# A change to a kernel

A Trainium2 kernel in raw Bass. Each change is traced through the code before it is run; then its result is given, and at the end why.

## The inputs

From the reference program:

~~~python
kernel_name = 'mk_gnn_resnorm_d2_gnn_r64_12c019'
_drawn_inputs = setup_inputs
def setup_inputs(seed: int=0):
    np.random.seed(seed)
    _w = jnp.asarray
    def _rec_inputs():
        import jax
        import jax.numpy as jnp
        _gk = jax.random.key(seed)
        x = 7.22e-05 + 1 * jax.random.normal(jax.random.fold_in(_gk, 1), (100000, 64), jnp.float32)
        src = jax.random.randint(jax.random.fold_in(_gk, 2), (50000,), 0, 100000, jnp.int32)
        dst = jnp.minimum((100000 * jax.random.uniform(jax.random.fold_in(_gk, 3), (50000,)) ** 2.0).astype(jnp.int32), 99999)
        _o = jnp.argsort(dst, stable=True)
        src = src[_o]
        dst = dst[_o]
        return (x, src, dst)
    x, src, dst = _rec_inputs()
    def _L0_gnn_setup():
        import jax, jax.numpy as jnp
        import numpy as np
        N = 2048
        IN_DIM = 64
        OUT_DIM = 64
        K = 6
        E = N * K
        key = jax.random.key(seed)
        k1, k2, k3, k4 = jax.random.split(key, 4)
        x = jax.random.normal(k1, (N, IN_DIM), dtype=jnp.float32)
        W = jax.random.normal(k2, (2 * IN_DIM, OUT_DIM), dtype=jnp.float32) / np.sqrt(2 * IN_DIM)
        b = jax.random.normal(k3, (OUT_DIM,), dtype=jnp.float32) * 0.01
        tgt = jnp.repeat(jnp.arange(N, dtype=jnp.int32), K)
        src = jax.random.randint(k4, (E,), 0, N, dtype=jnp.int32)
        edge_index = jnp.stack([tgt, src], axis=0)
        return {'x': x, 'W': W, 'b': b, 'edge_index': edge_index}
    _L0_gnn_all = _L0_gnn_setup()
    _L0_gnn_in = {k: v for k, v in _L0_gnn_all.items() if k in ('W', 'b')}
    del _L0_gnn_all
    def _L1_gnn_setup():
        import jax, jax.numpy as jnp
        import numpy as np
        N_NODES = 100000
        N_EDGES = 25000
        N_CHANNELS = 64
        HIDDEN_DIM = 32
        POLY_DEGREE = 5
        DEG_CLAMP = 1000000.0
        key = jax.random.key(seed)
        k1, k2, k3, k4, k5, k6 = jax.random.split(key, 6)
        x = jax.random.normal(k1, (N_NODES, N_CHANNELS), dtype=jnp.float32)
        edge_index = jax.random.randint(k2, (2, N_EDGES), 0, N_NODES, dtype=jnp.int32)
        fan1 = N_CHANNELS + 4
        W1 = jax.random.uniform(k3, (HIDDEN_DIM, fan1), jnp.float32, -1.0, 1.0) / np.sqrt(fan1)
        b1 = jax.random.uniform(k4, (HIDDEN_DIM,), jnp.float32, -1.0, 1.0) / np.sqrt(fan1)
        W2 = jax.random.uniform(k5, (POLY_DEGREE + 1, HIDDEN_DIM), jnp.float32, -1.0, 1.0) / np.sqrt(HIDDEN_DIM)
        b2 = jax.random.uniform(k6, (POLY_DEGREE + 1,), jnp.float32, -1.0, 1.0) / np.sqrt(HIDDEN_DIM)
        return {'x': x, 'edge_index': edge_index, 'W1': W1, 'b1': b1, 'W2': W2, 'b2': b2}
    _L1_gnn_all = _L1_gnn_setup()
    _L1_gnn_in = {k: v for k, v in _L1_gnn_all.items() if k in ('W1', 'b1', 'W2', 'b2')}
    del _L1_gnn_all
    return {'x': x, 'src': src, 'dst': dst, 'L0_gnn_W': _L0_gnn_in['W'], 'L0_gnn_b': _L0_gnn_in['b'], 'L1_gnn_W1': _L1_gnn_in['W1'], 'L1_gnn_b1': _L1_gnn_in['b1'], 'L1_gnn_W2': _L1_gnn_in['W2'], 'L1_gnn_b2': _L1_gnn_in['b2']}
def setup_inputs(seed=0):
    import zlib
    import numpy as np
    out = dict(_drawn_inputs(seed))
    spreads = {}
    factors = {'L0_gnn_b': 8.0}
    for name, (base, spread) in spreads.items():
        noise = np.random.default_rng([zlib.crc32(name.encode()), seed]).standard_normal(out[name].shape)
        drawn = base * np.exp(spread * noise) if base else spread * noise
        out[name] = jnp.asarray(drawn.astype(out[name].dtype))
    for name, factor in factors.items():
        out[name] = (out[name] * factor).astype(out[name].dtype)
    return out
~~~

## The kernel

This version passes the check below. Parts that the changes do not touch are left out, as marked.

~~~python
from contextlib import ExitStack, contextmanager
import concourse.bass as bass
from concourse import mybir
FP32, FP16, BF16 = mybir.dt.float32, mybir.dt.float16, mybir.dt.bfloat16
I32, U32, U8 = mybir.dt.int32, mybir.dt.uint32, mybir.dt.uint8
ALU = mybir.AluOpType
ACT = mybir.ActivationFunctionType
AX = mybir.AxisListType
ds = bass.ds
P = 128
N = 100000
C = 64
# ... lines 13 to 16 left out
NEG = -1e30
ROUND = 12582912.0
FAR = float(1 << 20)
# ... lines 20 to 23 left out
BANK = 512
ET = 392
EB = ET // 4
EARLY = 3
GT = 4
GPOS = GT * P
NG = 100
NT = NG * GT
NPOS = NG * GPOS
assert E + 2 * GPOS <= NPOS
BLK = 4
ZERO_ROW = NPOS
REC = 408 * P
REC_W = 17
FILLS = 50
FILL_W = N * C // P // FILLS
EXT = C + 2
KN = 10
# ... lines 42 to 47 left out
def semaphores(nc):
    held = []
    def sem(name):
        held.append(nc.alloc_semaphore(name))
        return held[-1]
    yield sem
    nc.clear_and_free_semaphores(held)
    nc.all_engine_barrier()
class Names:
    pass
class Chain:
    def __init__(self, eng, sem):
        self.eng, self.sem, self.n = eng, sem, 0
    def __call__(self, instruction):
        instruction.then_inc(self.sem, 1)
        self.n += 1
        self.eng.wait_ge(self.sem, self.n)
def settle(eng, k, *values):
    for v in values:
        eng.lower_val(v)
    eng.wait_ge(k.begun, 1)
    return values
def node_dma(eng, sem, dst, src):
    for a, b in zip(SPLIT, SPLIT[1:]):
        eng.dma_start(dst(a, b), src(a, b)).then_inc(sem, 16)
def build(nc, x, src, dst, W0, b0, W1, b1, W2, b2, out):
    def dram(name, shape, dt):
        return nc.dram_tensor(name, shape, dt).ap()
    d = Names()
    d.x, d.src, d.dst, d.out = x, src, dst, out
    d.W0, d.b0, d.W1, d.b1, d.W2, d.b2 = W0, b0, W1, b1, W2, b2
# ... lines 79 to 85 stand in the diff
    d.tab = [dram(f"tab{t}", [NPOS + P, C], FP32) for t in range(2)]
    with ExitStack() as keep:
        def sb(name, shape, dt=FP32):
            return keep.enter_context(nc.sbuf_tensor(name, shape, dt))
        k = Names()
        k.ident, k.upper, k.ones = sb("ident", [P, P]), sb("upper", [P, P]), sb("ones", [P, P])
# ... lines 92 to 107 stand in the diff
                mixing(nc, d, k, scope)
            with nc.sbuf_tensor("Xd", [P, NT, C], FP32) as Xd:
                k.Xd = Xd
                edge_pass(nc, d, k, "H5", gather=d.x1, store=d.tab[0], coef=5)
# ... lines 112 to 117 left out
def count_and_place(nc, d, k):
    with ExitStack() as scope:
        def sb(name, shape, dt=FP32):
            return scope.enter_context(nc.sbuf_tensor(name, shape, dt))
        sem = scope.enter_context(semaphores(nc))
# ... lines 123 to 125 left out
        pen = sb("pen", [P, BLK * P])
        mask = sb("mask", [P, GPOS])
        part = sb("part", [P, 2])
        fill = sb("fill", [P, FILL_W])
        edge_x = sb("edge_x", [P, EB, EARLY, C])
        x_at = sb("x_at", [P, ET + 8], U32)
# ... lines 132 to 137 stand in the diff
        const_ready, ids_ready, ids_blank = sem("const_ready"), sem("ids_ready"), sem("ids_blank")
# ... lines 139 to 144 stand in the diff
              nc.psum_tensor("tr_ps", [P, 4, BANK], FP32) as tr_ps, nc.Block() as block):
            @block.gpsimd
# ... lines 147 to 152 stand in the diff
                pool.memset(xpad[:, C + 1:C + 2], float(ZERO_ROW)).then_inc(init, 1)
                link(pool.memset(k.ident[:], 0.0))
                link(pool.affine_select(out=k.ident[:], in_=k.ident[:], compare_op=ALU.not_equal, fill=1.0,
                                        base=0, pattern=[[-1, P]], channel_multiplier=1))
# ... lines 157 to 159 left out
                link(pool.memset(mask[:], 1.0))
                link(pool.affine_select(out=mask[:], in_=mask[:], compare_op=ALU.is_gt, fill=0.0,
                                        base=GPOS - P, pattern=[[-1, GPOS]], channel_multiplier=1))
                pool.iota(part[:], [[-1, 2]], base=0, channel_multiplier=-2, allow_small_or_imprecise_dtypes=True)
# ... lines 164 to 169 stand in the diff
                dve.memset(ids[:], -1).then_inc(ids_blank, 1)
                link(dve.memset(rec0[:], 0.0))
                dve.memset(rec0[:, :, C:EXT], float(N)).then_inc(init, 1)
                dve.memset(x_at[:, ET:], 0)
                dve.wait_ge(ids_ready, 16 * 10)
                link(dve.tensor_copy(rows[:], ids[:]))
                link(dve.tensor_scalar(hirow[:], rows[:, 0], -(NR - 1) / 2, 1.0 / NR, ALU.add, ALU.mult))
                dve.tensor_scalar(hirow[:], hirow[:], ROUND, ROUND, ALU.add, ALU.subtract).then_inc(rows_ready, 1)
# ... lines 178 to 186 left out
                dve.tensor_scalar(pen[:], pen[:], 1.0, None, ALU.add).then_inc(keys_ready, 1)
            @block.tensor
            def _(pe):
                pe.wait_ge(const_ready, 1)
                pe.wait_ge(rows_ready, 1)
                for which in range(2):
                    for b in range(BLK):
                        last = pe.transpose(tr_ps[:, which, b * P:(b + 1) * P], rows[:, which, b, :], k.ident[:])
                    last.then_inc(tr_done, 1)
            @block.sync
            def _(sp):
                sp.wait_ge(ids_blank, 1)
                full = E // P
                for which, v in enumerate((d.src, d.dst)):
# ... lines 201 to 206 left out
                    sp.dma_start(ids[full - t:full - t + 1, which, BLK - 1, 0:E - full * P],
                                 v[full * P:E].unsqueeze(0)).then_inc(ids_ready, 16)
# ... lines 209 to 214 left out
                sp.wait_ge(rows_stored, 2 * BLK * 16)
        n_fills = 16 * (3 + FILLS)
        oh_ready, oh_used, far_done, dst_ready = (
            [sem(f"{nm}{s}") for s in range(2)] for nm in ("oh_ready", "oh_used", "far_done", "dst_ready"))
        zero_ready, counted, cch = sem("zero_ready"), sem("counted"), sem("cch")
        pref_in, pref_out = sem("pref_in"), sem("pref_out")
        at_ready, gathered, kept = ([sem(f"{nm}{s}") for s in range(2)] for nm in ("at_ready_x", "gathered_x", "kept_x"))
        with ExitStack() as inner:
            isb = lambda name, shape, dt=FP32: inner.enter_context(nc.sbuf_tensor(name, shape, dt))
# ... lines 224 to 229 left out
            at = isb("at_x", [P, 2, EARLY], U32)
# ... lines 231 to 237 left out
            block = inner.enter_context(nc.Block())
            @block.vector
            def _(dve):
# ... lines 241 to 287 left out
            def _(pool):
                with pool.Fori(0, EB // 2) as i:
                    for s in range(2):
                        again, before = settle(pool, k, i + 1, i)
                        pool.wait_ge(at_ready[s], again)
                        pool.wait_ge(kept[s], before)
                        for j in range(EARLY):
                            pool.indirect_dma_start(
                                out=rows_x[:, s, j, :], out_offset=None, in_=d.x,
                                in_offset=bass.IndirectOffsetOnAxis(ap=at[:, s, j:j + 1], axis=0),
                            ).then_inc(gathered[s], 16)
            @block.scalar
            def _(act):
                def fetch(i, s):
                    act.wait_ge(gathered[s], i * (16 * EARLY))
                    act.activation(at[:, s], x_at[:, ds(i * 8 + s * 4, EARLY)], ACT.Copy).then_inc(at_ready[s], 1)
                def dst_rows(i, u):
                    act.wait_ge(dst_ready[u], i)
                    for j in range(4):
                        last = act.activation(far[:, u, j], k.iota[:, 0:NROW], ACT.Abs, scale=-1.0,
                                              bias=hi[:, 1, ds(i * 2 + u + j * EB, 1)])
                    last.then_inc(far_done[u], 1)
                    act.wait_ge(far_done[u], i + 1)
                    act.wait_ge(oh_used[u], i)
                    act.activation(ohd[:, u], far[:, u], ACT.Relu, bias=1.0, scale=-1.0).then_inc(dst_ready[u], 1)
# ... lines 313 to 321 stand in the diff
                with act.Fori(0, EB // 2) as i:
                    for s in range(2):
                        dst_rows(i, s)
                        fetch(i + 1, s)
                        act.activation(edge_x[:, ds(i * 2 + s, 1)].rearrange("p a j c -> p (a j) c"), rows_x[:, s],
# ... lines 327 to 332 stand in the diff
                for w in range(3):
                    for h in range(2):
                        pe.matmul(cps[w][:, h, 0:NR], zero[:, 0:NP], zero[:, 0:NR], start=True, stop=True)
                with pe.Fori(0, EB // 2) as i:
# ... lines 337 to 350 left out
                pe.matmul(offps[:, 2:4], k.ones[0:NP, 0:NP], tot[:], start=True, stop=True).then_inc(pref_out, 1)
        two = lambda name: [sem(f"{name}{s}") for s in range(2)]
        rows_in, rows_used, dist_done, hiT_ready = two("rows_in"), two("rows_used"), two("dist_done"), two("hiT_ready")
        onehots, added, table_ready = two("onehots"), two("added"), two("table_ready")
        pos_ready = two("pos_ready")
        got, got_read = [sem(f"got{j}") for j in range(4)], [sem(f"got_read{j}") for j in range(4)]
        rec_ready, scattered, based = two("rec_ready"), two("scattered"), two("based")
        seeded, high_ready, low_left = sem("seeded"), two("high_ready"), two("low_left")
        late_at_ready, late_done = two("late_at_ready"), two("late_done")
        with ExitStack() as inner:
            isb = lambda name, shape, dt=FP32: inner.enter_context(nc.sbuf_tensor(name, shape, dt))
# ... lines 362 to 371 left out
            at, rank, base = isb("at", [P, 2, 4]), isb("rank", [P, 2, 4]), isb("base", [P, 2, 4])
            pos = isb("pos", [P, 2, 4], U32)
            rec = isb("rec_sb", [P, 2, 4, EXT])
            tps = [inner.enter_context(nc.psum_tensor(f"tps{s}", [NP, 2, BANK], FP32)) for s in range(2)]
            gps = [inner.enter_context(nc.psum_tensor(f"gps{j}", [P, BANK], FP32)) for j in range(4)]
            block = inner.enter_context(nc.Block())
            LAST = EB // 2 - 1
            @block.sync
            def _(sp):
                parts = d.node_max.rearrange("r f -> (r f)").rearrange("(p w) -> p w", p=P)
                sp.wait_ge(init, 4)
                for c in range(EB // 2, FILLS):
                    sp.dma_start(parts[:, c * FILL_W:(c + 1) * FILL_W], fill[:]).then_inc(fills, 16)
                with sp.Fori(0, EB // 2) as i:
                    sp.dma_start(parts[:, ds(i * FILL_W, FILL_W)], fill[:]).then_inc(fills, 16)
                    for s in range(2):
                        before, twice = settle(sp, k, i, i * 2)
                        sp.wait_ge(rows_used[s], before)
                        sp.wait_ge(dist_done[s], twice)
                        for to, of in ((hibc, d.hi_rows), (srcbc, d.src_rows)):
                            sp.dma_start(to[:, s], of[ds(i * GPOS + s * (ET // 2 * P), GPOS)].partition_broadcast(P)
                                         ).then_inc(rows_in[s], 16)
                sp.wait_ge(fills, n_fills)
            @block.vector
            def _(dve):
                def prepare(i, s):
                    dve.wait_ge(rows_in[s], i * 32 + 32)
                    for j in range(4):
                        t, n = ds(i * 4 + s * (ET // 2) + j, 1), (j + 1) * P
                        last = dve.scalar_tensor_tensor(eq[:, j, 0:n], srcbc[:, s, 0:n], recs[:, t, 1],
                                                        mask[:, GPOS - n:GPOS], ALU.is_equal, ALU.mult,
                                                        accum_out=rank[:, s, j:j + 1])
                    last.then_inc(rows_used[s], 1)
                    dve.wait_ge(added[s], i)
                    for j in range(4):
                        t = ds(i * 4 + s * (ET // 2) + j, 1)
                        dve.tensor_scalar(ohp[:, s, j], k.iota[:, 0:NROW], hi[:, 0, t], None, ALU.is_equal)
                        last = dve.tensor_scalar(ohc[:, s, j], k.iota[:], lo[:, 0, t], None, ALU.is_equal)
                    last.then_inc(onehots[s], 1)
                    dve.wait_ge(rows_used[s], i + 1)
                    dve.wait_ge(pos_ready[s], i)
                    dve.tensor_tensor(base[:, s], rank[:, s], pen[:, ds(i * 4 + s * (ET // 2), 4)], ALU.add
                                      ).then_inc(based[s], 1)
# ... lines 415 to 436 left out
            def _(pe):
# ... lines 438 to 470 left out
            def _(act):
                def rows(i, s):
                    act.wait_ge(rows_in[s], i * 32 + 32)
# ... lines 474 to 479 left out
                    act.activation(hiT[:, s], dist[:], ACT.Relu, bias=1.0, scale=-1.0).then_inc(hiT_ready[s], 1)
# ... lines 481 to 492 left out
                def high(s, batches):
                    act.wait_ge(added[s], batches)
                    act.activation(table[:, s, 0], tps[s][:, :, 0:NR], ACT.Copy).then_inc(high_ready[s], 1)
                def low(s, batches):
                    act.wait_ge(low_left[s], batches + 1)
                    act.activation(table[:, s, 1], tps[s][:, :, 0:NR], ACT.Copy).then_inc(table_ready[s], 1)
# ... lines 499 to 512 left out
                high(1, LAST)
                records(LAST, 0)
                rows(LAST, 1)
                low(1, LAST)
                high(0, LAST + 1)
# ... lines 518 to 524 stand in the diff
                        in_offset=bass.IndirectOffsetOnAxis(ap=late_at[:, s], axis=0),
                    ).then_inc(late_done[s], 16)
                for s in range(2):
                    pool.wait_ge(late_at_ready[s], 1)
                    gather(s)
                with pool.Fori(0, EB // 2) as i:
                    for s in range(2):
                        again, twice = settle(pool, k, i + 1, i + 2)
                        pool.wait_ge(pos_ready[s], again)
                        pool.wait_ge(rec_ready[s], again)
                        for j in range(4):
                            pool.indirect_dma_start(
                                out=d.rec, out_offset=bass.IndirectOffsetOnAxis(ap=pos[:, s, j:j + 1], axis=0),
                                in_=rec[:, s, j, :], in_offset=None, bounds_check=REC - 1, oob_is_err=False,
                            ).then_inc(scattered[s], 16)
                        settle(pool, k)
                        pool.wait_ge(late_at_ready[s], twice)
                        gather(s)
# ... lines 543 to 632 stand in the diff
    with ExitStack() as scope:
        def sb(nm, shape, dt=FP32):
            return scope.enter_context(nc.sbuf_tensor(f"{nm}_{name}", shape, dt))
        def ps(nm, shape):
            return [scope.enter_context(nc.psum_tensor(f"{nm}{s}_{name}", shape, FP32)) for s in range(2)]
        sem = scope.enter_context(semaphores(nc))
        def two(nm):
            return [sem(f"{nm}{s}_{name}") for s in range(2)]
        at = sb("at", [P, 2, GT], U32)
        to = sb("to", [P, 2, GT], U32) if scatter is not None else None
        rows = sb("rows", [P, 2, GT, width])
        own = sb("own", [P, 2, GT, C]) if not project and not first else None
# ... lines 645 to 659 stand in the diff
        away = two("away")
        begun, ich = (sem(f"{nm}_{name}") for nm in ("begun", "ich"))
        at_table = k.dst_at if first else k.last_at
        LAST = NG // 2 - 1
        block = scope.enter_context(nc.Block())
# ... lines 665 to 667 left out
        def _(pool):
            def gather_group(i, s):
                again, = settle(pool, k, i + 1)
                pool.wait_ge(at_ready[s], again)
                pool.wait_ge(z_ready[s], i)
                for j in range(GT):
# ... lines 674 to 676 left out
                    ).then_inc(gathered[s], 16)
            def scatter_group(i, s):
                again, = settle(pool, k, i + 1)
                pool.wait_ge(back_ready[s], again)
# ... lines 681 to 702 left out
            if scatter is not None:
                for s in range(2):
                    pool.wait_ge(away[s], NG // 2 * GT * 16)
        @block.sync
        def _(sp):
            if project:
                sp.wait_ge(zeros_set, 1)
                parts = d.node_sum.rearrange("r f -> (r f)").rearrange("(p w) -> p w", p=P)
                with sp.Fori(0, NG // 2) as i:
                    sp.dma_start(parts[:, ds(i * FILL_W, FILL_W)], zeros[:]).then_inc(fills, 16)
                    sp.dma_start(d.tab[1][ds(i * (2 * GPOS), 2 * GPOS), :].rearrange("(p r) f -> p (r f)", p=P),
                                 zeros[:, 0:2 * GPOS * C // P]).then_inc(fills, 16)
# ... lines 715 to 722 stand in the diff
                with sp.Fori(0, n) as i:
                    for s in range(2):
                        sp.wait_ge(back_ready[s], i + 1)
                        sp.dma_start(store[ds(i * (2 * GPOS) + s * GPOS, GPOS), :].rearrange("(j p) f -> p j f", p=P),
# ... lines 727 to 730 left out
        @block.scalar
        def _(act):
            def fetch(i, s):
                act.wait_ge(gathered[s], i * (GT * 16))
# ... lines 735 to 769 stand in the diff
            n = rounds(act)
            for s in range(2):
                fetch(0, s)
            with act.Fori(0, n) as i:
                prepare(i, 0)
# ... lines 775 to 777 left out
                fetch(i + 1, 1)
                give_back(i, 1)
        @block.vector
        def _(dve):
# ... lines 782 to 796 stand in the diff
                        dve.tensor_tensor(k.w[:, tiles], last_D, last_D, ALU.mult)
                        for j in range(GT):
                            D = rows[:, s, j, C:C + 1]
                            dve.tensor_scalar(k.Xd[:, ds(i * (2 * GT) + s * GT + j, 1), :].rearrange("p a c -> p (a c)"),
                                              rows[:, s, j, 0:C], D, None, ALU.mult)
# ... lines 802 to 804 left out
                    elif not project:
                        dve.wait_ge(own_ready[s], i + 1)
                        for j in range(GT):
                            last = dve.scalar_tensor_tensor(z[:, s, j], rows[:, s, j],
                                                            k.w[:, ds(i * (2 * GT) + s * GT + j, 1)],
                                                            own[:, s, j], ALU.mult, ALU.add)
                        last.then_inc(z_ready[s], 1)
                    dve.wait_ge((vT_done if project else zT_done)[s], i + 1)
# ... lines 813 to 830 stand in the diff
                else:
# ... lines 832 to 838 stand in the diff
                pe.wait_ge(scanned[s], i)
                pe.matmul(vT[s][:], k.Wb[:], xT[:, s], start=True, stop=True).then_inc(vT_done[s], 1)
            def turn_back(i, s):
                again, = settle(pe, k, i + 1)
                pe.wait_ge(scanned[s], again)
# ... lines 844 to 848 left out
            if project:
                pe.wait_ge(begun, 1)
                turn(0, 0)
                product(0, 0)
# ... lines 853 to 863 stand in the diff
                for s in range(2):
                    turn(i, s)
                    turn_back(i, s)
def node_pass(nc, d, k, scope, layer):
    def sb(nm, shape, dt=FP32):
        return scope.enter_context(nc.sbuf_tensor(f"{nm}_n{layer}", shape, dt))
    def ps(nm, shape):
        return scope.enter_context(nc.psum_tensor(f"{nm}_n{layer}", shape, FP32))
# ... lines 872 to 877 left out
        sb(nm, [NP, NBUF, KN]) for nm in ("total", "mean", "ssq", "std", "rstd", "rsq"))
# ... lines 879 to 881 left out
    if not layer:
        xT = sb("xT", [P, 2, KN // 2, P])
        xTp = ps("xTp", [P, KN // 2, P])
        ap = [ps(f"ap{s}", [NP, KN, C]) for s in range(2)]
        k.sums_ps = ps("sums", [1, BANK])
        zero = sb("zero", [P, BANK], BF16)
    with ExitStack() as sems:
        sem = sems.enter_context(semaphores(nc))
        (loaded, pre_done, y_done, sum_done, mean_done, cent_done, sq_done, ssq_done, std_done, rstd_done, rsq_done,
         res_done, side, stored, xT_done, xT_ready, a_done, summed) = (
            [sem(f"{nm}{s}_n{layer}") for s in range(NBUF)] for nm in (
                "loaded", "pre_done", "y_done", "sum_done", "mean_done", "cent_done", "sq_done", "ssq_done", "std_done",
                "rstd_done", "rsq_done", "res_done", "side", "stored", "xT_done", "xT_ready", "a_done", "summed"))
        zeroed = sem(f"zeroed_n{layer}")
        sum2_done = [sem(f"sum2_done{s}_n{layer}") for s in range(NBUF)]
        block = sems.enter_context(nc.Block())
# ... lines 898 to 914 left out
        def before(i, s, n, sems):
# ... lines 916 to 920 left out
        def wait_before(eng, i, s, n, sems):
            found = before(i, s, n, sems)
# ... lines 923 to 925 left out
        def _(sp):
            def load(i, s):
                cols = columns(i, s)
                sp.wait_ge(y_done[s], i)
                if not layer:
                    sp.wait_ge(xT_done[s], i)
                node_dma(sp, loaded[s], lambda a, b: xin[a:b, s], lambda a, b: table[a:b, cols, :])
                node_dma(sp, loaded[s], lambda a, b: agg[a:b, s], lambda a, b: edges[a:b, cols, :])
            def store(i, s):
                cols = columns(i, s)
                sp.wait_ge(res_done[s], i + 1)
                if not layer:
                    sp.wait_ge(side[s], i + 1)
                node_dma(sp, stored[s], lambda a, b: target[a:b, cols, :], lambda a, b: res[a:b, s])
            staggered(sp, (0, load), (4, store))
            for s in range(NBUF):
                sp.wait_ge(stored[s], NCH // NBUF * 32)
        @block.gpsimd
        def _(pool):
            def centre(i, s):
                pool.wait_ge(mean_done[s], i + 1)
                pool.wait_ge(res_done[s], i)
                pool.wait_ge(sq_done[s], i)
                pool.tensor_tensor(cent[:, s], y[:, s], bc(mean[:, s], C), ALU.subtract).then_inc(cent_done[s], 1)
            def scale(i, s):
                pool.wait_ge(cent_done[s], i + 1)
                pool.wait_ge(rstd_done[s], i + 1)
                pool.wait_ge(stored[s], i * 32)
                if not layer:
                    pool.wait_ge(summed[s], i)
                pool.tensor_tensor(res[:, s, :, 0:C], cent[:, s], bc(rstd[:, s], C), ALU.mult).then_inc(res_done[s], 1)
            staggered(pool, (2, scale), (0, centre))
        @block.scalar
        def _(act):
# ... lines 960 to 981 left out
        def _(dve):
# ... lines 983 to 1031 left out
        if not layer:
            @block.tensor
            def _(pe):
# ... lines 1035 to 1043 left out
                def product(i, s):
                    pe.wait_ge(xT_ready[s], i + 1)
                    wait_before(pe, i, s, 2, pre_done)
                    for j in range(KN // 2):
                        last = pe.matmul(ap[s % 2][:, 2 * j:2 * j + 2, :], xT[:, s % 2, j, 0:NP], k.Wd[:],
                                         start=True, stop=True)
                    last.then_inc(a_done[s], 1)
                def sums(i, s):
# ... lines 1052 to 1058 left out
def mixing(nc, d, k, scope):
    def sb(nm, shape):
        return scope.enter_context(nc.sbuf_tensor(nm, shape, FP32))
# ... lines 1062 to 1066 left out
    with ExitStack() as own:
        sem = own.enter_context(semaphores(nc))
        w_in, vch, to_pe, of_pe, to_act, of_act = (sem(x) for x in ("c_w_in", "c_vch", "c_to_pe", "c_of_pe", "c_to_act", "c_of_act"))
        cps = own.enter_context(nc.psum_tensor("c_ps", [P, BANK], FP32))
        block = own.enter_context(nc.Block())
        total = float(N * C)
        @block.sync
        def _(sp):
            sp.dma_start(w1[:], d.W1).then_inc(w_in, 16)
            sp.dma_start(b1[:], d.b1.unsqueeze(1)).then_inc(w_in, 16)
            sp.dma_start(b2[:], d.b2.unsqueeze(0)).then_inc(w_in, 16)
            with nc.allow_non_contiguous_dma(reason="192 weights, turned"):
                sp.dma_start(w2[:], d.W2.rearrange("k h -> h k")).then_inc(w_in, 16)
# ... lines 1080 to 1114 left out
        def _(act):
            act.wait_ge(to_act, 1)
            act.activation(feat[:, C + 1:C + 2], tiny[:, 3:4], ACT.Sqrt).then_inc(of_act, 1)
            act.wait_ge(to_act, 2)
            act.activation(cf[:, 0:NCOEF], lg[:, 0:NCOEF], ACT.Exp).then_inc(of_act, 1)
        @block.tensor
        def _(pe):
            pe.wait_ge(to_pe, 1)
            pe.matmul(cps[0:1, 0:1], qs[:], k.ones[0:NP, 0:1], start=True, stop=True).then_inc(of_pe, 1)
            pe.wait_ge(to_pe, 2)
            pe.matmul(cps[0:HID, 0:F], k.ones[0:1, 0:HID], feat[:], start=True, stop=True).then_inc(of_pe, 1)
            pe.wait_ge(to_pe, 3)
            pe.wait_ge(w_in, 64)
            pe.matmul(cps[0:1, 0:NCOEF], h[:, 1:2], w2[:], start=True, stop=True).then_inc(of_pe, 1)
            pe.wait_ge(to_pe, 4)
            pe.matmul(cps[:, 0:8], k.ones[0:1, 0:P], cf[:], start=True, stop=True).then_inc(of_pe, 1)
# ... lines 1131 to 1146 left out
~~~

## The check

Each version is built for the chip and then run in the instruction-level simulator with its race detector on. The run must end, and the outputs must be finite and agree with the reference within bounds. A version can fail by a data race, a semaphore race, a deadlock, NaN or inf, wrong values, a read of memory that it has not written, or a refusal by the build. The simulator fills memory that was never written with NaN and refuses most reads of bytes that still belong to an earlier tile. The race detector takes semaphore waits and drains, with what follows from them, as order. Queue order serves between TensorE's matmuls and transposes, except in the row-tile case below; on another engine it does not order a compute instruction's write after an earlier compute instruction's read, whatever the distance. It also counts as data races, when nothing orders them, two engines on one PSUM bank and 32-partition quadrant, reads included; two matmuls from different row tiles of one tiling mode into one bank and quadrant; and two Pool instructions in which different Q7 cores both read or both write the same 16 partitions, the cores being counted from each operand's start partition. A wait on an engine's compute instruction covers its earlier compute instructions. Most reads of SBUF or PSUM bytes last written under another tensor's name are refused, padding included.

## Change 1, to the kernel above

~~~diff
--- before.py
+++ after.py
@@ -79,7 +79,6 @@
     d.src_rows = dram("src_rows", [ET * P], FP32)
     d.hi_rows = dram("hi_rows", [ET * P], FP32)
     d.rec = dram("rec", [REC, EXT], FP32)
-    d.marks = dram("marks", [BLK * P * P], U8)
     d.node_max = dram("node_max", [N, C], FP32)
     d.node_sum = dram("node_sum", [N, C], FP32)
     d.x1 = dram("x1", [N + 1, EXT], FP32)
@@ -92,16 +91,14 @@
         k.iota = sb("iota", [P, NR], FP16)
         k.D, k.last, k.qsum = sb("D", [NP, NC]), sb("last", [NP, NC]), sb("qsum", [NP, NC])
         ahead = 2 * GT
-        k.dst_at = sb("dst_at", [P, BLK * P + ahead], U32)
-        k.to = sb("to", [P, BLK * P], U32)
+        k.dst_at, k.to = sb("dst_at", [P, NT + ahead], U32), sb("to", [P, NT], U32)
         k.last_at, k.w = sb("last_at", [P, NT + ahead], U32), sb("w", [P, NT])
         k.coef, k.eps, k.rounds = sb("coef", [P, 8]), sb("eps", [P, 1]), sb("rounds", [1, 1], I32)
-        k.Wd, k.Wb = sb("Wd", [P, P]), sb("Wb", [C + 1, C])
+        k.Wd, k.Wb = sb("Wd", [P, P]), sb("Wb", [EXT + 1, 2 * C])
         k.begun = nc.alloc_semaphore("begun")
         count_and_place(nc, d, k)
         with nc.sbuf_tensor("cont", [C, NPOS], U8) as cont:
             k.cont = cont
-            read_records(nc, d, k)
             edge_pass(nc, d, k, "M", stream=d.rec, scatter=d.node_max)
             with ExitStack() as scope:
                 node_pass(nc, d, k, scope, 0)
@@ -132,6 +129,7 @@
         rec0 = sb("rec0", [P, REC_W, EXT])
         zrow = sb("zrow", [P, C])
         xpad = sb("xpad", [1, EXT])
+        wa, wb = sb("wa", [P, C]), sb("wb", [P, C])
         start = sb("start", [NP, 2, NC])
         init = sem("init")
         fills, rec_filled = sem("fills"), sem("rec_filled")
@@ -139,6 +137,7 @@
         rows_ready, rows_stored = sem("rows_ready"), sem("rows_stored")
         tr_done, tr_free, keys_ready = sem("tr_done"), sem("tr_free"), sem("keys_ready")
         vch, pch = sem("vch"), sem("pch")
+        weights_in, blank_Wb = sem("weights_in"), sem("blank_Wb")
         with (nc.sbuf_tensor("ids", [P, 2, BLK, P], I32) as ids,
               nc.sbuf_tensor("id_rows", [P, 2, BLK, P], FP32) as rows,
               nc.sbuf_tensor("hirow", [P, BLK, P], FP32) as hirow,
@@ -147,6 +146,7 @@
             def _(pool):
                 pool.sem_inc(k.begun, 1)
                 link = Chain(pool, pch)
+                pool.memset(k.Wb[:], 0.0).then_inc(blank_Wb, 1)
                 pool.memset(fill[:], NEG).then_inc(init, 1)
                 pool.memset(zrow[:], 0.0).then_inc(init, 1)
                 link(pool.memset(xpad[:], 0.0))
@@ -164,6 +164,22 @@
                 pool.iota(k.iota[:], [[1, NR]], base=0, channel_multiplier=0, allow_small_or_imprecise_dtypes=True)
                 pool.memset(k.eps[:], EPS)
                 pool.memset(k.ones[:], 1.0).then_inc(const_ready, 1)
+                link(pool.memset(k.Wd[:], 0.0))
+                pool.wait_ge(weights_in, 7 * 16)
+                for h in range(2):
+                    a, b = h * C, (h + 1) * C
+                    link(pool.tensor_tensor(k.Wd[a:b, a:b], wa[a:b, :], wb[a:b, :], ALU.subtract))
+            @block.scalar
+            def _(act):
+                for h in range(2):
+                    act.dma_start(wa[h * C:(h + 1) * C, :], d.W0[0:C, :]).then_inc(weights_in, 16)
+                    act.dma_start(wb[h * C:(h + 1) * C, :], d.W0[C:2 * C, :]).then_inc(weights_in, 16)
+                act.wait_ge(blank_Wb, 1)
+                act.dma_start(k.Wb[0:C, 0:C], d.W0[C:2 * C, :]).then_inc(weights_in, 16)
+                act.dma_start(k.Wb[EXT:EXT + 1, 0:C], d.b0.unsqueeze(0)).then_inc(weights_in, 16)
+                act.wait_ge(const_ready, 1)
+                act.dma_start(k.Wb[EXT - 1:EXT, C:2 * C], k.ones[0:1, 0:C]).then_inc(weights_in, 16)
+                act.wait_ge(weights_in, 7 * 16)
             @block.vector
             def _(dve):
                 link = Chain(dve, vch)
@@ -313,9 +329,6 @@
                 for s in range(2):
                     fetch(0, s)
                 act.wait_ge(init, 4)
-                act.dma_start(d.rec.rearrange("(p a r) f -> p a (r f)", p=P, r=REC_W),
-                              rec0[:].rearrange("p r f -> p (r f)").unsqueeze(1).to_broadcast(
-                                  [P, REC // P // REC_W, REC_W * EXT])).then_inc(rec_filled, 16)
                 act.dma_start(d.x1[N:N + 1, :], xpad[:]).then_inc(fills, 16)
                 for tab in d.tab:
                     act.dma_start(tab[NPOS:NPOS + P, :], zrow[:]).then_inc(fills, 16)
@@ -327,6 +340,15 @@
                                        ACT.Copy).then_inc(kept[s], 1)
                 act.wait_ge(pref_in, 2)
                 act.activation(k.D[:], k.D[:], ACT.Sqrt).then_inc(pref_out, 1)
+            @block.sync
+            def _(sp):
+                parts = d.rec.rearrange("(p a r) f -> p a (r f)", p=P, r=REC_W)
+                sp.wait_ge(init, 4)
+                with sp.Fori(0, REC // P // REC_W) as c:
+                    done, = settle(sp, k, c)
+                    sp.wait_ge(kept[0], done)
+                    sp.dma_start(parts[:, ds(c, 1), :], rec0[:].rearrange("p r f -> p (r f)").unsqueeze(1)
+                                 ).then_inc(rec_filled, 16)
             @block.tensor
             def _(pe):
                 pe.wait_ge(zero_ready, 1)
@@ -518,7 +540,7 @@
                 records(LAST, 1)
             @block.gpsimd
             def _(pool):
-                pool.wait_ge(rec_filled, 16)
+                pool.wait_ge(rec_filled, REC // P // REC_W * 16)
                 def gather(s):
                     pool.indirect_dma_start(
                         out=late_x[:, s, :], out_offset=None, in_=d.x,
@@ -543,90 +565,6 @@
                 for s in range(2):
                     pool.wait_ge(scattered[s], EB // 2 * 64)
                     pool.wait_ge(late_done[s], (EB // 2 + 1) * 16)
-def read_records(nc, d, k):
-    with ExitStack() as scope:
-        def sb(name, shape, dt=FP32):
-            return scope.enter_context(nc.sbuf_tensor(name, shape, dt))
-        sem = scope.enter_context(semaphores(nc))
-        raw = sb("raw", [P, 2, P, EXT])
-        ids = sb("ids3", [P, BLK, P + 2, 2])
-        same = sb("same", [P, BLK, P], U8)
-        val = sb("val", [P, 2, BLK, P])
-        tmp = sb("tmp", [P, BLK, P])
-        ps = [scope.enter_context(nc.psum_tensor(f"idx_ps{w}", [P, BANK], FP32)) for w in range(2)]
-        loaded, taken, edges_in = [sem(f"loaded{s}") for s in range(2)], sem("taken"), sem("edges_in")
-        blank, marked, stored, bcast = sem("blank"), sem("marked"), sem("stored"), sem("bcast")
-        vch, tr_in, tr_out = sem("vch3"), sem("tr_in3"), sem("tr_out3")
-        wa, wb = sb("wa", [P, C]), sb("wb", [P, C])
-        weights_in, pch = sem("weights_in"), sem("pch3")
-        block = scope.enter_context(nc.Block())
-        @block.sync
-        def _(sp):
-            sp.wait_ge(blank, 1)
-            tiles = d.rec[1:1 + NPOS, :].rearrange("(t p) f -> t p f", p=P)
-            with nc.allow_non_contiguous_dma(reason="two ids for each tile"):
-                for b in range(BLK):
-                    n = min(P, NT - b * P)
-                    for end, at in ((0, b * P * P), (P + 1, b * P * P + P + 1)):
-                        v = d.rec[at:at + n * P, C:EXT].rearrange("(t p) f -> t p f", p=P)
-                        sp.dma_start(ids[0:n, b, end, :], v[:, 0, :]).then_inc(edges_in, 16)
-            for b in range(BLK):
-                n = min(P, NT - b * P)
-                if b >= 2:
-                    sp.wait_ge(taken, b - 1)
-                sp.dma_start(raw[0:n, b % 2], tiles[b * P:b * P + n]).then_inc(loaded[b % 2], 16)
-            sp.wait_ge(marked, 1)
-            sp.dma_start(d.marks.rearrange("(b t p) -> t b p", t=P, p=P), same[:]).then_inc(stored, 16)
-            sp.wait_ge(stored, 16)
-            q = NPOS // 4
-            for c in range(4):
-                sp.dma_start(k.cont[:, c * q:(c + 1) * q], d.marks[c * q:(c + 1) * q].partition_broadcast(C)
-                             ).then_inc(bcast, 16)
-            sp.wait_ge(bcast, 64)
-        @block.vector
-        def _(dve):
-            link = Chain(dve, vch)
-            dve.memset(ids[:], 0.0).then_inc(blank, 1)
-            dve.memset(k.dst_at[:, BLK * P:], 0)
-            dve.memset(k.last_at[:, NT:], 0)
-            dve.wait_ge(blank, 1)
-            for b in range(BLK):
-                n = min(P, NT - b * P)
-                dve.wait_ge(loaded[b % 2], 16 * (b // 2 + 1))
-                dve.tensor_copy(ids[0:n, b, 1:P + 1, :], raw[0:n, b % 2, :, C:EXT]).then_inc(taken, 1)
-            dve.wait_ge(taken, BLK)
-            dve.wait_ge(edges_in, 2 * BLK * 16)
-            src_of = lambda shift: ids[:, :, shift:shift + P, 1]
-            dve.tensor_tensor(same[:], src_of(1), src_of(0), ALU.is_equal).then_inc(marked, 1)
-            link(dve.tensor_copy(val[:, 0], ids[:, :, 1:P + 1, 0]))
-            link(dve.tensor_tensor(tmp[:], src_of(1), src_of(2), ALU.is_equal))
-            dve.scalar_tensor_tensor(val[:, 1], tmp[:], FAR, src_of(1), ALU.mult, ALU.add).then_inc(tr_in, 1)
-            dve.wait_ge(tr_out, 1)
-            dve.tensor_copy(k.dst_at[:, 0:BLK * P], ps[0][:])
-            link(dve.tensor_copy(k.to[:, 0:BLK * P], ps[1][:]))
-        @block.tensor
-        def _(pe):
-            pe.wait_ge(tr_in, 1)
-            for w in range(2):
-                for b in range(BLK):
-                    last = pe.transpose(ps[w][:, b * P:(b + 1) * P], val[:, w, b, :], k.ident[:])
-            last.then_inc(tr_out, 1)
-        @block.scalar
-        def _(act):
-            act.dma_start(k.Wb[0:C, :], d.W0[C:2 * C, :]).then_inc(weights_in, 16)
-            act.dma_start(k.Wb[C:C + 1, :], d.b0.unsqueeze(0)).then_inc(weights_in, 16)
-            for h in range(2):
-                act.dma_start(wa[h * C:(h + 1) * C, :], d.W0[0:C, :]).then_inc(weights_in, 16)
-                act.dma_start(wb[h * C:(h + 1) * C, :], d.W0[C:2 * C, :]).then_inc(weights_in, 16)
-            act.wait_ge(weights_in, 6 * 16)
-        @block.gpsimd
-        def _(pool):
-            link = Chain(pool, pch)
-            link(pool.memset(k.Wd[:], 0.0))
-            pool.wait_ge(weights_in, 6 * 16)
-            for h in range(2):
-                a, b = h * C, (h + 1) * C
-                link(pool.tensor_tensor(k.Wd[a:b, a:b], wa[a:b, :], wb[a:b, :], ALU.subtract))
 def edge_pass(nc, d, k, name, gather=None, stream=None, store=None, scatter=None, coef=None, inner=False):
     project, first = stream is not None, coef == 5
     width = EXT if first or project else C
@@ -645,15 +583,20 @@
         z = sb("z", [P, 2, GT, C]) if not project else rows
         sums = sb("sums", [C, 2, GPOS])
         back = sb("back", [P, 2, GT, C])
-        zT = ps("zT", [C, BANK])
+        zT = ps("zT", [EXT if project else C, BANK])
         backT = ps("backT", [P, BANK])
         if project:
             zeros = sb("zeros", [P, FILL_W])
             fills, zeros_set = sem("fills_M"), sem("zeros_set")
-            xT = sb("xT", [C + 1, 2, GPOS])
+            xT = sb("xT", [EXT + 1, 2, GPOS])
             pen = sb("pen", [C, 2, GPOS])
-            vT = ps("vT", [C, BANK])
+            behind = sb("behind", [P, 2, GT, 2])
+            goes_on = sb("goes_on", [P, 2, GT])
+            srcs = sb("srcs", [P, 2, GPOS + 1])
+            vT = ps("vT", [2 * C, BANK])
             xT_ready, pen_ready, vT_done = two("xT_ready"), two("pen_ready"), two("vT_done")
+            compared, ids_kept, marked = two("compared"), two("ids_kept"), two("marked")
+            srcs_ready = two("srcs_ready")
         at_ready, gathered = two("at_ready"), two("gathered")
         own_ready, z_ready, zT_done = two("own_ready"), two("z_ready"), two("zT_done")
         scanned, backT_done, back_ready = two("scanned"), two("backT_done"), two("back_ready")
@@ -715,8 +658,12 @@
                     for s in range(2):
                         before, = settle(sp, k, i)
                         sp.wait_ge(zT_done[s], before)
+                        sp.wait_ge(ids_kept[s], before)
                         sp.dma_start(rows[:, s], stream[ds(i * (2 * GPOS) + s * GPOS + 1, GPOS), :]
                                      .rearrange("(j p) f -> p j f", p=P)).then_inc(gathered[s], 16)
+                        with nc.allow_non_contiguous_dma(reason="two ids of each record"):
+                            sp.dma_start(behind[:, s], stream[ds(i * (2 * GPOS) + s * GPOS + 2, GPOS), C:EXT]
+                                         .rearrange("(j p) f -> p j f", p=P)).then_inc(gathered[s], 16)
                 sp.wait_ge(fills, NG // 2 * 32)
             if store is not None:
                 n = rounds(sp)
@@ -735,35 +682,40 @@
                 act.activation(at[:, s], at_table[:, ds(i * (2 * GT) + s * GT, GT)], ACT.Copy
                                ).then_inc(at_ready[s], 1)
             def prepare(i, s):
-                if project:
-                    act.wait_ge(scanned[s], i)
-                    act.activation(pen[:, s], k.cont[:, ds(i * (2 * GPOS) + s * GPOS, GPOS)], ACT.Copy,
-                                   bias=NEG, scale=-NEG).then_inc(pen_ready[s], 1)
-                elif not first:
+                if not first:
                     act.wait_ge(z_ready[s], i)
                     act.activation(own[:, s], k.Xd[:, ds(i * (2 * GT) + s * GT, GT), :], ACT.Copy,
                                    scale=k.coef[:, coef:coef + 1]).then_inc(own_ready[s], 1)
             def turned(i, s):
                 act.wait_ge(zT_done[s], i + 1)
                 act.wait_ge(vT_done[s], i)
-                act.activation(xT[0:C, s], zT[s][:], ACT.Copy).then_inc(xT_ready[s], 1)
+                act.activation(xT[0:EXT, s], zT[s][:], ACT.Copy).then_inc(xT_ready[s], 1)
+            def source(i, s):
+                act.wait_ge(vT_done[s], i + 1)
+                act.wait_ge(marked[s], i)
+                act.wait_ge(srcs_ready[1 - s], i + s)
+                act.activation(srcs[C:2 * C, s, 0:1], srcs[C:2 * C, 1 - s, GPOS:], ACT.Copy)
+                act.activation(srcs[C:2 * C, s, 1:], vT[s][C:2 * C, :], ACT.Copy).then_inc(srcs_ready[s], 1)
             def give_back(i, s):
                 act.wait_ge(backT_done[s], i + 1)
                 act.wait_ge(away[s], i * (16 if scatter is None else 16 * GT))
+                if project:
+                    act.wait_ge(ids_kept[s], i + 1)
                 if scatter is not None:
                     act.activation(to[:, s], k.to[:, ds(i * (2 * GT) + s * GT, GT)], ACT.Copy)
                 act.activation(back[:, s].rearrange("p j c -> p (j c)"), backT[s][:, 0:GT * C], ACT.Copy
                                ).then_inc(back_ready[s], 1)
             if project:
-                prepare(0, 0)
+                act.wait_ge(begun, 1)
                 turned(0, 0)
+                source(0, 0)
                 with act.Fori(0, LAST) as i:
                     for s in range(2):
-                        prepare(i + s, 1 - s)
                         turned(i + s, 1 - s)
+                        source(i + s, 1 - s)
                         give_back(i, s)
-                prepare(LAST, 1)
                 turned(LAST, 1)
+                source(LAST, 1)
                 for s in range(2):
                     give_back(LAST, s)
                 return
@@ -782,15 +734,27 @@
             n = rounds(dve)
             if project:
                 dve.memset(zeros[:], 0.0).then_inc(zeros_set, 1)
-                dve.memset(xT[C:C + 1, :, :], 1.0).then_inc(begun, 1)
+                dve.memset(srcs[C:2 * C, 1, GPOS:], -2.0)
+                dve.memset(xT[C:EXT + 1, :, :], 1.0).then_inc(begun, 1)
+                dve.memset(k.dst_at[:, NT:], 0)
+                dve.memset(k.last_at[:, NT:], 0)
             dve.memset(sums[:, 1, GPOS - 1:GPOS], 0.0).then_inc(ich, 1)
             dve.wait_ge(ich, 1)
             with dve.Fori(0, n) as i:
                 for s in range(2):
-                    if not project:
+                    tiles = ds(i * (2 * GT) + s * GT, GT)
+                    if project:
+                        dve.wait_ge(gathered[s], i * 32 + 32)
+                        dve.tensor_tensor(goes_on[:, s], rows[:, s, :, C + 1], behind[:, s, :, 1], ALU.is_equal
+                                          ).then_inc(compared[s], 1)
+                        dve.tensor_copy(k.dst_at[:, tiles], rows[:, s, :, C])
+                        dve.wait_ge(compared[s], i + 1)
+                        dve.scalar_tensor_tensor(k.to[:, tiles], goes_on[:, s], FAR, rows[:, s, :, C + 1],
+                                                 ALU.mult, ALU.add).then_inc(ids_kept[s], 1)
+                        dve.wait_ge(ids_kept[s], i + 1)
+                    else:
                         dve.wait_ge(gathered[s], i * (GT * 16) + GT * 16)
                         dve.wait_ge(zT_done[s], i)
-                        tiles = ds(i * (2 * GT) + s * GT, GT)
                     if first:
                         last_D = rows[:, s, :, C]
                         dve.tensor_copy(k.last_at[:, tiles], rows[:, s, :, C + 1])
@@ -813,18 +777,23 @@
                     dve.wait_ge(backT_done[s], i)
                     dve.wait_ge(scanned[1 - s], i + s)
                     state = sums[:, 1 - s, GPOS - 1:GPOS]
+                    cont = k.cont[:, ds(i * (2 * GPOS) + s * GPOS, GPOS)]
                     if project:
+                        dve.wait_ge(srcs_ready[s], i + 1)
+                        dve.tensor_tensor(cont, srcs[C:2 * C, s, 1:], srcs[C:2 * C, s, 0:GPOS], ALU.is_equal
+                                          ).then_inc(marked[s], 1)
+                        dve.wait_ge(marked[s], i + 1)
+                        dve.tensor_scalar(pen[:, s], cont, 1.0, -NEG, ALU.subtract, ALU.mult).then_inc(pen_ready[s], 1)
                         dve.wait_ge(pen_ready[s], i + 1)
-                        dve.tensor_tensor_scan(sums[:, s], pen[:, s], vT[s][:], state, ALU.add, ALU.max
+                        dve.tensor_tensor_scan(sums[:, s], pen[:, s], vT[s][0:C, :], state, ALU.add, ALU.max
                                                ).then_inc(scanned[s], 1)
                     else:
-                        cont = k.cont[:, ds(i * (2 * GPOS) + s * GPOS, GPOS)]
                         dve.tensor_tensor_scan(sums[:, s], cont, zT[s][:], state, ALU.mult, ALU.add
                                                ).then_inc(scanned[s], 1)
         @block.tensor
         def _(pe):
             def turn(i, s):
-                again, rows_in = settle(pe, k, i + 1, i * 16 + 16)
+                again, rows_in = settle(pe, k, i + 1, i * 32 + 32)
                 if project:
                     pe.wait_ge(gathered[s], rows_in)
                     pe.wait_ge(xT_ready[s], i)
@@ -832,7 +801,7 @@
                     pe.wait_ge(z_ready[s], again)
                     pe.wait_ge(scanned[s], i)
                 for j in range(GT):
-                    last = pe.transpose(zT[s][:, j * P:(j + 1) * P], z[:, s, j, 0:C], k.ident[:])
+                    last = pe.transpose(zT[s][:, j * P:(j + 1) * P], z[:, s, j, 0:EXT if project else C], k.ident[:])
                 last.then_inc(zT_done[s], 1)
             def product(i, s):
                 pe.wait_ge(xT_ready[s], i + 1)
@@ -853,11 +822,11 @@
                 with pe.Fori(0, LAST) as i:
                     for s in range(2):
                         turn(i + s, 1 - s)
+                        product(i + s, 1 - s)
                         turn_back(i, s)
-                        product(i + s, 1 - s)
                 turn(LAST, 1)
+                product(LAST, 1)
                 turn_back(LAST, 0)
-                product(LAST, 1)
                 turn_back(LAST, 1)
                 return
             with pe.Fori(0, rounds(pe)) as i:
~~~

### Trace

1. Hunks in order.
   - `d.marks` is dropped.
   - `k.dst_at` becomes [P,408], `k.to` [P,400] and `k.Wb` [67,128]. The `read_records` call is removed.
   - `count_and_place` gains `wa`, `wb`, `weights_in`, `blank_Wb`, Pool memsets and subtracts, and seven ACT DMAs.
   - The single fill of `d.rec` becomes 24 SP DMAs, and the Pool wait becomes `REC // P // REC_W * 16`.
   - The `read_records` body is removed.
   - Pass M: `zT` has 66 partitions, `xT` 67 and `vT` 128. New are `behind`, `goes_on`, `srcs` and four semaphore pairs.
   - SP loads two DMAs per slot. ACT loses the project `prepare` and gains `source`. DVE computes `dst_at`, `to`, `cont` and `pen`. PE transposes 66 columns and issues `product` before `turn_back`.

2. Weights. Is 7*16 reachable? There are four DMAs in the `h` loop, then W0 and b0 into `k.Wb`, then the ones row: 7, so 112. Pool increments `blank_Wb` first and `const_ready` before its own `wait_ge(weights_in, 7 * 16)`, so ACT never waits on something behind Pool's wait. The `k.Wb` DMAs follow `act.wait_ge(blank_Wb, 1)`, and the ones source follows `const_ready`. The three destinations are disjoint: rows 0:64 cols 0:64, row 66 cols 0:64, row 65 cols 64:128. Everything else is the memset zero.

3. Pool cores. The `h=1` subtract starts at partition 64, so its cores, counted from the start, differ from those of the memset of `k.Wd`. `link` waits after that memset and after each subtract, and those waits cover earlier Pool work. The Trainium skill (GPSIMD, instruction dispatch) asks for such a semaphore wait where a Pool instruction reads partitions that a different core wrote in the preceding one. Closed.

4. Record fill. 408/17 = 24 blocks of [128, 17*66 = 1122]; `rec0` flattened and unsqueezed is [128,1,1122]. Trip 0 waits for `kept[0]` ≥ 0, trip 12 for 12, trip 23 for 23; `kept[0]` ends at EB//2 = 49. `init` reaches 4 from `fill`, `zrow`, `xpad` and `rec0`. `kept` depends on x gathers, not on `rec`, so there is no cycle. Pool waits for 24*16 = 384 before its first scatter. That is the full total, so sharing the semaphore among DMAs in flight is harmless. `rec0` lives in the outer scope, past that wait. Closed.

5. Values of the new product. `xT` rows are 0:64 x, 64 dst, 65 src, 66 ones. DVE sets 64:67 to 1.0 from partition 64, and ACT later overwrites 0:66. Output partitions 0:64 give x·W + b0; 64:128 give src*1.0 plus zeros. Could 0 times garbage give NaN? Every record is filled with zeros and N before the scatter, so the operands are finite. Ids up to 100000 are exact in fp32.

6. Index tables. The old code compared `src_of(1)` with `src_of(2)`, records 1+pos and 2+pos. The new loads start at +1 and +2, and column C+1 is the src id again. The last `behind` load covers 49*1024+512+2 = 50690 up to 51202, below 52224. `k.to` is last written at 49*8+4 = 396..399, inside 400. The look-ahead fetch of `dst_at` in H5 reaches column 407, and 400:408 is memset in M. `last_at` has its tail memset too. Padding still gives id N, with `to` = FAR+N, or N where a real record follows; both are past the bound `N - 1`. Closed.

7. `cont` and the penalty. Position 0 compares with -2.0 instead of record 0; both are unequal to a real id, so cont = 0. (0-1)*1e30 = -1e30 and (1-1)*1e30 = 0, the old `pen` values. Both `is_equal` inputs start at partition 64 and the output at 0, so the skill's warning about two inputs in different quadrants does not apply. The scan has only one PSUM tensor, `vT[s][0:C]`.

8. Load reuse. `gathered[s]` rises 32 per trip; PE and DVE both wait for 32, 64, ..., 1600. Can a later load's partial counts satisfy an earlier wait? SP issues trip i only after `zT_done[s]` ≥ i and `ids_kept[s]` ≥ i, both after the readers passed 32*i. `ids_kept` comes after the DVE reads of `rows` and `behind`, and `zT_done` after the transposes. `goes_on` is rewritten after the wait for the previous `ids_kept`. ACT reads `k.to` after `ids_kept[s]` ≥ i+1. Closed.

9. `srcs` hand-over. `source(0,0)` reads `srcs[...,1,GPOS:]`, memset before the `begun` memset, and ACT waits for `begun`. Then `source(0,1)` waits for `srcs_ready[0]` ≥ 1 and `source(1,0)` for `srcs_ready[1]` ≥ 1; at trip 25, `source(25,1)` waits for 26; the last, `source(49,1)`, waits for 50. Is ACT's overwrite of slot 1 ordered after ACT's own earlier read of its last column? `source(i,0)` made that read and increments `srcs_ready[0]` to i+1, the very value waited for. For slot 0, `srcs_ready[1]` ≥ i covers `source(i-1,1)`. DVE reads are covered by `marked[s]` ≥ i, and DVE reads after `srcs_ready[s]` ≥ i+1. Closed.

10. PSUM. ACT reads `vT` quadrants 2 and 3 while DVE may scan quadrants 0 and 1. The Trainium skill (PSUM) says different quadrants of one bank run clean. `product(i,s)` overwrites all four: `scanned[s]` ≥ i covers DVE, and `xT_ready[s]` ≥ i+1 comes from `turned(i,s)`, issued on ACT after `source(i-1,s)`, which it covers. `zT` is read only by `turned`, and the next `turn` waits for `xT_ready[s]` ≥ i. Six banks are used, as before.

11. `pen` is now written by DVE. Its last reader in that slot is the scan of trip i-1. `wait_ge(scanned[1 - s], i + s)` precedes the write and covers that older scan: for s=0 it needs slot 1 of trip i-1, for s=1 slot 0 of trip i. `marked` and `pen_ready` order the two new reads after writes.

12. Deadlock by the new order. PE: T00, P00, T01, P01, B00, T10, P10, B01, ... ACT: turned/source(0,0), turned/source(0,1), give(0,0), turned/source(1,0), give(0,1). P01 needs xT_ready[1]=1, which ACT gives after `source(0,0)`, needing only P00. Scan(0,0) needs vT_done, srcs_ready and backT_done ≥ 0. B00 follows it; P10 needs scanned[0]=1, already there. T10 needs load (1,0), which needs ids_kept[0]=1, set before scan(0,0). Middle, P(25,1) needs scan(24,1), which needs backT_done[1] ≥ 24, from B(23,1), issued earlier. End: T(49,1), P(49,1), B(49,0), B(49,1) match ACT's two closing `give_back` calls. No cycle.

13. Space. The persistent tables shrink by 896 bytes against 256 more for `k.Wb` and 512 for `wa`/`wb` while placing. M gains about 4.2 KB beside the 51200-byte `cont`, with small tiles otherwise. `srcs` partitions 0:64 are never read.

14. Weighing. No printed line yields a fault. The riskiest new access is ACT's `srcs` carry column across slots, closed by `act.wait_ge(srcs_ready[1 - s], i + s)`; next is the `vT` overwrite, closed by `pe.wait_ge(xT_ready[s], i + 1)`. The forecast is a pass, with residual risk in left-out lines.

Verdict before the run: it passes the check (chance of passing: 85 in 100).

### Result

The version passed the check.

## Why change 1 passed

A near version failed with a semaphore race:

~~~text
SemaphoreRace: Pool (I-80) waits for semaphore $114 weights_in >= 96, which can be met by Activation (I-86) (incremented it to 16), Activation (I-87) (incremented it to 32), Activation (I-88) (incremented it to 48), Activation (I-89) (incremented it to 64), Activation (I-91) (incremented it to 80), Activation (I-92) (incremented it to 96) and also by Activation (I-87) (incremented it to 32), Activation (I-88) (incremented it to 48), Activation (I-89) (incremented it to 64), Activation (I-91) (incremented it to 80), Activation (I-92) (incremented it to 96), Activation (I-94) (incremented it to 112): on hardware the wait may pass after either.
~~~

From that version to this one:

~~~diff
--- before.py
+++ after.py
@@ -166,5 +166,5 @@
                 pool.memset(k.ones[:], 1.0).then_inc(const_ready, 1)
                 link(pool.memset(k.Wd[:], 0.0))
-                pool.wait_ge(weights_in, 6 * 16)
+                pool.wait_ge(weights_in, 7 * 16)
                 for h in range(2):
                     a, b = h * C, (h + 1) * C
~~~

The change makes seven ACT DMAs share `weights_in`: two into `wa` and two into `wb`, the W0 and `b0` loads into `k.Wb`, and the row of ones. Pool subtracts `wb` from `wa` after `pool.wait_ge(weights_in, 7 * 16)`. That is the full total of 112, so it passes only when all seven have landed.

The near version waited for 6 * 16 = 96. The message shows two sets of increments that reach 96: I-86 to I-92, and I-87 to I-94 without I-86. The second lets Pool pass while I-86, likely the first load of `wa`, is still in flight. The extra DMA, likely I-94, starts after `const_ready`, which Pool raises before its wait, so the order of the two engines does not exclude this. The rule is in the message. The Trainium skill (DMA) says the same: DMAs in flight on one semaphore can fill each other's counts, and only the full total means that all data landed.

The removed block had six such DMAs and waited for `6 * 16`, also its full total. In pass M the two loads per slot share `gathered[s]`, but the next pair is held by `zT_done[s]` and `ids_kept[s]`, so each multiple of 32 is a full total.

On a chip. No chip run of this version is shown, and a pass in the simulator leaves that open.

The trace in hindsight. The forecast was right. Step 2 decided it by counting seven DMAs and 112. It asked only "Is 7*16 reachable?", though; that fewer would be ambiguous was left unsaid there, while step 4 used the full total argument for `rec_filled` and step 8 closed `gathered[s]`.

Step 10 is false in "ACT reads `vT` quadrants 2 and 3 while DVE may scan quadrants 0 and 1". `dve.wait_ge(srcs_ready[s], i + 1)` stands before the scan of that bank, so ACT's read is finished; its next read follows a product that waits for `scanned[s]`. The pass settles for the simulator the doubts on the `srcs` carry column and the new PE order.

To carry over. When a change adds a DMA to a semaphore that other DMAs in flight share, recount them and check that the consumer waits for the full total, since a wait for one fewer can be met with a needed load missing.
